# Four-layer graph network with edge attributes, layer norms and batch norm

A Trainium2 kernel in raw Bass, and a series of changes to it. Each change is traced through the code, then its result is given.

The kernel builds an edge-count matrix from one-hot tiles: Pool, ScalarE and VectorE make the tiles for 42 groups of up to 512 edges, and TensorE multiplies them into PSUM. Three layers then aggregate through that matrix with operands split into high and low parts, project, and pass through a layer norm. The last layer streams edge attributes through a nine-slot ring `ea`, adds rows of `x3_dram` that Pool gathers into a three-slot ring `xg`, applies Relu, scatters the sums into 32-node windows of `x3T`, and runs a hidden layer over chunks of nodes. SBUF regions are reused across phases, and hand-placed semaphores order the engines and the DMAs. A flag computed from the edge lists selects a slower path, under `pool.If` and `dve.If`, for edges that do not fit the windows.

## The inputs

The reference program's inputs, by name, type and shape:

~~~text
x: float32 [1250, 512]
src: int32 [21250]
dst: int32 [21250]
edge_attr_512: float32 [21250, 512]
L0_gnn_W1: float32 [512, 512]
L0_gnn_b1: float32 [512]
L0_gnn_W2: float32 [512, 512]
L0_gnn_b2: float32 [512]
L1_gnn_W1: float32 [512, 256]
L1_gnn_b1: float32 [256]
L1_gnn_W2: float32 [256, 512]
L1_gnn_b2: float32 [512]
L2_gnn_W: float32 [512, 512]
L2_gnn_b: float32 [512]
L3_gnn_W1: float32 [512, 512]
L3_gnn_b1: float32 [512]
L3_gnn_W2: float32 [512, 512]
L3_gnn_b2: float32 [512]
L3_gnn_gamma: float32 [512]
L3_gnn_beta: float32 [512]
~~~

## The kernel

This version passes the check below. Parts that the changes do not touch are left out, as marked.

~~~python
from contextlib import ExitStack
import concourse.bass as bass
from concourse import mybir
F32 = mybir.dt.float32
F32R = mybir.dt.float32r
BF16 = mybir.dt.bfloat16
F16 = mybir.dt.float16
I32 = mybir.dt.int32
ALU = mybir.AluOpType
ACT = mybir.ActivationFunctionType
AX = mybir.AxisListType
P = 128
N = 1250
D = 512
DH = 256
E = 21250
KC = D // P
NT = (N + P - 1) // P
TAIL = N - (NT - 1) * P
TPG = 4
GE = P * TPG
NG = (E + GE - 1) // GE
LAST = E - (NG - 1) * GE
LAST_P, LAST_R = divmod(LAST - P * 2, 2)
W = 38
NCODE = NT * W
CH = 418
CS = CH - 2
NCH = 3
CUTS = [(0, CH), (CH, 2 * CS + 2), (2 * CS + 2, N)]
BLOCK_SPAN = 7
BE = 256
NB = GE // BE
EW = 32
RING = 9
RING_C = 3
HOTS = 4
XRING = 3
FLAG_AT = 24
ACT_LOS = (2, 1, 2, 1)
NPAIR = NG // 2
LATE = 9
CSTEP = 180
NODE_CUTS = [0] + [CSTEP * (i + 1) - 24 for i in range(6)] + [N]
NCUT = len(NODE_CUTS) - 1
CGROUPS = NG // NCUT
CMAX = max(b - a for a, b in zip(NODE_CUTS, NODE_CUTS[1:]))
XTILES = 4
TLAG = 3
EPS = 1e-5
assert CS * (NCH - 1) + CH == N and NCODE <= 512 and NG == 2 + NT * HOTS and NG % 2 == 0 and NB * EW * 2 == P and CGROUPS * NCUT == NG
assert BLOCK_SPAN * GE + 1 <= 4096 and BE < LAST < GE and (TPG * 2 + 3) * NG <= 512
def rows(j):
    return P if j < NT - 1 else TAIL
def gnn_kernel(nc, x, src, dst, edge_attr, w01, b01, w02, b02, w11, b11, w12, b12, w2, b2,
               w31, b31, w32, b32, gamma, beta, out, x3_dram):
    with ExitStack() as ctx:
        cursor = [(nc.sbuf_base + 31) // 32 * 32]
        def place(nbytes):
            at = cursor[0]
            cursor[0] += (nbytes + 31) // 32 * 32
            return at
        def at(name, shape, dtype, offset):
            return nc.alloc_sbuf_tensor_at(name, shape, dtype, offset=offset)
        def sb(name, shape, dtype):
            size = 2 if dtype in (BF16, F16) else 4
            n = 1
            for s in shape[1:]:
                n *= s
            return at(name, shape, dtype, place(n * size))
        def sem(name):
            return ctx.enter_context(nc.semaphore(name))
# ... lines 73 to 86 left out
        countsT_x = at("countsT_x", [P, NT, N], F32, r_a)
        def f32(ap):
            return ap if ap.dtype == F32 else ap.bitcast(F32)
        def diagonal_of(c):
            main = c[:, :, :].rearrange("p j n -> p (j n)")[:, 0:(NT - 1) * (N + P)].rearrange("p (j r) -> p j r", r=N + P)[:, :, 0:P]
            return main, c[:, NT - 1, (NT - 1) * P:N]
# ... lines 93 to 97 left out
        codeT = at("codeT", [P, TPG, NG], F32, a); a += NG * TPG * 4
        src_loT = at("src_loT", [P, TPG, NG], F32, a); a += NG * TPG * 4
        hiT = at("hiT", [P, TPG, NG], F32, a); a += NG * TPG * 4
        relT = at("relT", [P, TPG, NG], F32, a); a += NG * TPG * 4
        ltT = at("ltT", [P, TPG, NG], F32, a); a += NG * TPG * 4
        validT = at("validT", [P, TPG, NG], F32, a); a += NG * TPG * 4
        loT_i = at("loT_i", [P, TPG, NG], I32, a); a += NG * TPG * 4
        hiT_i = at("hiT_i", [P, TPG, NG], I32, a); a += NG * TPG * 4
        row_at = a
        hot_abs = at("hot_abs", [P, HOTS, 2, P], BF16, a); a += HOTS * 2 * P * 2
        a = max(a, r_a + (KC * N * 4 + 2 * CH * 4 + 31) // 32 * 32)
        u_lo = at("u_lo", [P, NT, D], F32R, a)
        h1_hi0 = at("h1_hi0", [P, KC, N], F32R, r_z)
        h1_lo0 = at("h1_lo0", [P, KC, N], F32R, r_a)
        h1_f0 = at("h1_f0", [P, 2, CH], F32, r_a + KC * N * 4)
        w02_hi = at("w02_hi", [P, KC, D], F32R, r_w)
        w02_lo = at("w02_lo", [P, KC, D], F32R, r_w + KC * D * 4)
        row = {}
        for n in ("dst_i", "src_i"):
# ... lines 117 to 142 left out
        def ea_slot(i):
            early = z2_lo_at // (TPG * D * 4)
            if early <= i < early + RING_C:
                return at(f"ea{i}", [P, TPG, D], F32, r_c + (XRING + i - early) * TPG * D * 4)
            return at(f"ea{i}", [P, TPG, D], F32, r_a + (i if i < early else i - RING_C) * TPG * D * 4)
# ... lines 148 to 159 left out
        srcT_i = sb("srcT_i", [P, TPG, NG], I32)
        idx4 = sb("idx4", [P, XRING, TPG], I32)
        iota_n = sb("iota_n", [P, N], F16)
        hot_w = at("hot_w", [P, RING, TPG, EW], F32, w11_at)
        assert RING * TPG * EW <= 3 * D and w11_at + 4 * D * 4 <= w2_at
        zn = at("zn", [P, 2, D], F32, w2_at)
        h1 = at("h1", [P, KC, CMAX], F32, w2_at + 2 * D * 4)
        assert 2 * D + KC * CMAX <= KC * D
        base_i = sb("base_i", [1, 1 + NB, NG], I32)
        gap = sb("gap", [1, 2 * NG - 1 + NG - BLOCK_SPAN + NCUT - 1], F32)
        flag3 = sb("flag3", [1, 4], F32)
        bad_col = sb("bad_col", [P, 1], F32)
        flag_i = sb("flag_i", [1, 1], I32)
        eps_s = sb("eps_s", [P, 1], F32)
        one_s = sb("one_s", [P, 1], F32)
        scale_d = at("scale_d", [P, KC, P], F32, w11_at)
        shift_d = at("shift_d", [P, KC, P], F32, w11_at + D * 4)
        ones_s = at("ones_s", [P, P], F32, w11_at + 3 * D * 4)
        stats = sb("stats", [P, 2, 6], F32)
        mv = sb("mv", [P, 2, 2], F32)
        std = sb("std", [P, 2], F32)
        rstd = sb("rstd", [P, 2], F32)
        nmr = sb("nmr", [P, 2], F32)
        deg = sb("deg", [P, 4, NT], F32)
        degt = sb("degt", [P, 4, NT], F32)
# ... lines 185 to 188 left out
        ps = ctx.enter_context(nc.psum_tensor("ps", [P, 8, 512], F32))
# ... lines 190 to 236 left out
        def node_rows(t):
            return t[0:(NT - 1) * P, :].rearrange("(j p) d -> p j d", p=P)
        def w_view(t):
            return t.rearrange("(k p) n -> p k n", p=P)
        def feature_cols(t):
            return t.rearrange("(c p) -> p c", p=P)
        def ea_rows(g):
            return edge_attr[g * GE:(g + 1) * GE, :].rearrange("(b p r) d -> p b (r d)", b=NB, r=2)
        def at_chunk(q):
            return CGROUPS * q + CGROUPS + 3
        def act_lo(g):
            return range(TPG - ACT_LOS[g % HOTS], TPG)
        def halves(i):
            return 2 * i, 2 * i + 1
        def chunk_ready(q):
            return 4 * min(CGROUPS // 2 * (q + 1), NPAIR)
        block = ctx.enter_context(nc.Block())
        @block.sync
        def _(sp):
            sp.wait_ge(row_pad, 2)
            for n, t in (("dst_i", dst), ("src_i", src)):
                sp.dma_start(row[n][0:NG - 1, :], t[0:(NG - 1) * GE].rearrange("(g e) -> g e", e=GE)).then_inc(rows_loaded, 16)
                sp.dma_start(row[n][NG - 1:NG, 0:LAST],
                             t[(NG - 1) * GE:E].rearrange("(a e) -> a e", a=1)).then_inc(rows_loaded, 16)
            for i in range(3):
                sp.dma_start(xn[:, 3 * i:3 * i + 3, :], node_rows(x)[:, 3 * i:3 * i + 3, :]).then_inc(x_loaded[i], 16)
            sp.dma_start(xn[0:TAIL, NT - 1, :], x[(NT - 1) * P:N, :]).then_inc(x_loaded[3], 16)
            sp.dma_start(w01_s[:, :, :], w_view(w01)).then_inc(w01_loaded, 16)
            sp.dma_start(cols[:, 0, :], feature_cols(b01), allow_slow_non_contiguous=True).then_inc(cols_loaded, 16)
            sp.dma_start(w02_s[:, :, :], w_view(w02)).then_inc(w02_loaded, 16)
            for t, b in ((b02_b, b02), (b11_b, b11), (b12_b, b12), (b2_b, b2)):
                sp.dma_start(t[:, :], b.partition_broadcast(P)).then_inc(bias_loaded, 16)
            sp.dma_start(w11_s[:, :, :], w_view(w11)).then_inc(w1_loaded, 16)
            sp.dma_start(w12_s[:, :, :], w_view(w12)).then_inc(w1_loaded, 16)
            sp.dma_start(w2_s[:, :, :], w_view(w2)).then_inc(w2_loaded, 16)
            for i, b in enumerate((b31, b32, gamma, beta)):
                sp.dma_start(cols[:, 1 + i, :], feature_cols(b), allow_slow_non_contiguous=True).then_inc(cols_loaded, 16)
            sp.wait_ge(g_ready, NT)
            sp.dma_start(w31_s[:, :, :], w_view(w31)).then_inc(w3_loaded, 16)
            sp.dma_start(w32_s[:, :, :], w_view(w32)).then_inc(w3_loaded, 16)
            sp.wait_ge(agg_done[2], NCH * KC)
            def load(g):
                s = g % RING
                if g >= RING:
                    sp.wait_ge(scat_done, g - RING + 1)
                if g < NG - 1:
                    sp.dma_start(ea[s][:, :, :].rearrange("p (b r) d -> p b (r d)", b=NB), ea_rows(g)).then_inc(ea_loaded[s], 16)
                    return
                e0 = g * GE
                sp.dma_start(ea[s][:, 0:2, :].rearrange("p r d -> p (r d)"),
                             edge_attr[e0:e0 + BE, :].rearrange("(p r) d -> p (r d)", r=2)).then_inc(ea_loaded[s], 16)
                sp.dma_start(ea[s][0:LAST_P, 2:4, :].rearrange("p r d -> p (r d)"),
                             edge_attr[e0 + BE:e0 + BE + 2 * LAST_P, :].rearrange("(p r) d -> p (r d)", r=2)).then_inc(ea_loaded[s], 16)
            early = z2_lo_at // (TPG * D * 4) + RING_C
            for g in range(early):
                load(g)
            for j in range(NT):
                sp.wait_ge(x_ready, 2 * NT + j + 1)
                sp.dma_start(x3_dram[j * P:j * P + rows(j), :], xn[0:rows(j), j, :]).then_inc(x3_stored, 16)
            sp.wait_ge(y_done, 3 * NT)
            for g in range(early, NG):
                load(g)
            for j in range(NT):
                sp.wait_ge(x_ready, 3 * NT + j + 1)
                sp.dma_start(out[j * P:j * P + rows(j), :], xn[0:rows(j), j, :]).then_inc(out_stored, 16)
            sp.wait_ge(x3_stored, 16 * NT)
            sp.wait_ge(out_stored, 16 * NT)
        @block.gpsimd
        def _(pool):
            pool.memset(ident[:, :], 0.0).then_inc(consts, 1)
            pool.wait_ge(consts, 1)
            pool.affine_select(out=ident[:, :], in_=ident[:, :], compare_op=ALU.not_equal, fill=1.0, base=0,
                               pattern=[[-1, P]], channel_multiplier=1).then_inc(consts, 1)
            pool.iota(iota_n[:, :], [[1, N]], base=0, channel_multiplier=0, allow_small_or_imprecise_dtypes=True).then_inc(consts, 1)
            pool.memset(eps_s[:, :], EPS).then_inc(consts, 1)
            pool.memset(one_s[:, :], 1.0).then_inc(consts, 1)
            pool.memset(f32(counts[:, :, :]), 0.0).then_inc(counts_set, 1)
            pool.wait_ge(counts_set, 1)
# ... lines 315 to 318 left out
            def lo_hots(g):
                slot = g % HOTS
                if g >= HOTS:
                    pool.wait_ge(cnt_done, g - HOTS + 1)
                for r in range(act_lo(g)[0]):
                    ins = pool.tensor_scalar(hot_lo[:, slot, r, :], iota_n[:, 0:P], src_loT[:, r, g:g + 1], None, ALU.is_equal)
                ins.then_inc(lo_ready, 1)
            for g in range(NG):
                lo_hots(g)
            pool.wait_ge(w02_split, 1)
            pool.tensor_tensor(w02_lo[:, :, :], w02_s[:, :, :], w02_hi[:, :, :].bitcast(F32), ALU.subtract).then_inc(w02_split, 1)
            pool.wait_ge(bias_loaded, 64)
            for j in range(NT):
                pool.tensor_tensor(xn[0:rows(j), j, :], xn[0:rows(j), j, :], b02_b[0:rows(j), :], ALU.add).then_inc(xb_ready[0], 1)
            pool.wait_ge(w11_split, 1)
            pool.tensor_tensor(w11_lo[:, :, :], w11_s[:, :, :], w11_hi[:, :, :].bitcast(F32), ALU.subtract).then_inc(w11_split, 1)
            for j in range(NT):
                pool.wait_ge(g_relu, j + 1)
                pool.tensor_tensor(g_lo[0:rows(j), j, :], g_f[0:rows(j), j % 4, :], g_hi[0:rows(j), j, :].bitcast(F32),
                                   ALU.subtract).then_inc(g_ready, 1)
            for j in range(NT):
                pool.wait_ge(xs_done, j + 1)
                pool.tensor_tensor(xs_lo[0:rows(j), j, :], xs_f[0:rows(j), j % 2, :], xs_hi[0:rows(j), j, :].bitcast(F32),
                                   ALU.subtract).then_inc(xs_ready, 1)
            pool.wait_ge(w2_split, 1)
            pool.tensor_tensor(w2_lo[:, :, :], w2_s[:, :, :], w2_hi[:, :, :].bitcast(F32), ALU.subtract).then_inc(w2_split, 1)
            for j in range(NT):
                pool.tensor_tensor(xn[0:rows(j), j, :], xn[0:rows(j), j, :], b2_b[0:rows(j), :], ALU.add).then_inc(xb_ready[2], 1)
            pool.wait_ge(flag_ready, 1)
            pool.wait_ge(x3_stored, 16 * NT)
            pool.wait_ge(agg_done[2], NCH * KC)
            irregular = pool.value_load(flag_i[0:1, 0:1], min_val=0, max_val=1)
            with pool.If(irregular > 0):
                def fix_load(g, r, attrs):
                    n = g * TPG + r
                    pool.tensor_copy(idx4[:, 0, 0:1], srcT_i[:, r:r + 1, bass.ds(g, 1)].rearrange("p a b -> p (a b)")).then_inc(fix_idx, 1)
                    pool.wait_ge(fix_idx, n + 1)
                    pool.sem_inc(idx_seen, 1)
                    pool.indirect_dma_start(out=xg[:, 0, 0, :], out_offset=None, in_=x3_dram[:, :],
                                            in_offset=bass.IndirectOffsetOnAxis(ap=idx4[:, 0, 0:1], axis=0)).then_inc(fix_x, 16)
                    pool.dma_start(xg[0:attrs.shape[0], 1, 0, :], attrs).then_inc(fix_e, 16)
                    pool.wait_ge(fix_added, n * KC + KC + 1)
                with pool.Fori(0, NG - 1) as g:
                    for r in range(TPG):
                        fix_load(g, r, edge_attr[bass.ds(g * GE, GE), :].rearrange("(b p r) d -> b r p d", b=NB, r=2)[r // 2, r % 2, :, :])
                for r in range(TPG):
                    e0 = (NG - 1) * GE + r // 2 * BE
                    fix_load(NG - 1, r, edge_attr[e0 + r % 2:min(e0 + BE, E):2, :])
            def gather(g):
                slot = g % XRING
                for r in range(TPG):
                    if g >= XRING:
                        pool.wait_ge(add_done, TPG * (g - XRING) + r + 1)
                    pool.indirect_dma_start(out=xg[:, slot, r, :], out_offset=None, in_=x3_dram[:, :],
                                            in_offset=bass.IndirectOffsetOnAxis(ap=srcT_i[:, r, g:g + 1], axis=0)).then_inc(xg_loaded[slot][r], 16)
            for g in range(NG):
                gather(g)
        @block.scalar
        def _(act):
            def evac_T(n, j, dst_t):
                act.wait_ge(xT_done, n + 1)
                act.copy(dst_t[:, :, P * j:P * j + rows(j)],
                         ps[:, n % 2, :].rearrange("p (c n) -> p c n", c=KC)[:, :, 0:rows(j)]).then_inc(xT_evac, 1)
            for layer, blocks in enumerate((KC, DH // P, KC)):
# ... lines 383 to 385 left out
            for j in range(NT):
                evac_T(j, j, xT0)
            act.wait_ge(consts, 5)
            abs_made = [0]
            def act_hots(g):
                slot = g % HOTS
                if g >= HOTS:
                    act.wait_ge(cnt_done, g - HOTS + 1)
                for i, r in enumerate(act_lo(g)):
                    act.activation(hot_abs[:, slot, i, :], iota_n[:, 0:P], ACT.Abs, bias=src_loT[:, r, g:g + 1], scale=-1.0).then_inc(abs_ready, 1)
                for i, r in enumerate(act_lo(g)):
                    abs_made[0] += 1
                    act.wait_ge(abs_ready, abs_made[0])
                    ins = act.activation(hot_lo[:, slot, r, :], hot_abs[:, slot, i, :], ACT.Relu, bias=one_s[:, 0:1], scale=-1.0)
                ins.then_inc(act_lo_ready, 1)
            def evac_u(j):
                act.wait_ge(u_done, j + 1)
                act.copy(u_hi[0:rows(j), j, :], ps[0:rows(j), 2 + j % 2, :]).then_inc(u_evac, 1)
            act.wait_ge(idx_ready, 1)
            for g in range(NG):
                act_hots(g)
                if g % HOTS == 2 and g > 2:
                    evac_u(g // HOTS - 1)
            evac_u(NT - 1)
            def evac_agg(layer, nc_, emit):
                with act.Fori(0, NCH) as i:
                    for cc in range(nc_):
                        act.wait_ge(agg_done[layer], i * nc_ + cc + 1)
                        emit(cc, bass.ds(i * CS, CH))
            act.wait_ge(u_done, NT)
# ... lines 416 to 422 left out
            def sqrt_var(n):
                act.wait_ge(ln_step, 2 * n + 2)
                act.activation(std[:, n % 2:n % 2 + 1], mv[:, n % 2, 1:2], ACT.Sqrt, bias=eps_s[:, 0:1]).then_inc(std_ready, 1)
            def norm_and_turn(cT):
                for j in range(NT - 1):
# ... lines 428 to 441 left out
            def relu_g(j):
                act.wait_ge(g_read, j + 1)
                act.activation(g_hi[0:rows(j), j, :], g_f[0:rows(j), j % 4, :], ACT.Relu)
                act.activation(g_f[0:rows(j), j % 4, :], g_f[0:rows(j), j % 4, :], ACT.Relu).then_inc(g_relu, 1)
            for j in range(NT):
                act.wait_ge(xT_done, NT + j + 1)
# ... lines 448 to 456 left out
            act.activation(degt[:, 1, :], degt[:, 0, :], ACT.Sqrt).then_inc(deg_sq, 1)
            evac_agg(1, DH // P, lambda cc, n: act.copy(z1T[:, cc, n], ps[:, cc, 0:CH]).then_inc(agg_evac[1], 1))
            act.wait_ge(deg_step, 5)
            act.activation(degt[:, 3, :], degt[:, 2, :], ACT.Sqrt).then_inc(deg_sq, 1)
            def scale_x(j):
                act.wait_ge(x_ready, NT + j + 1)
                if j >= 2:
                    act.wait_ge(xs_ready, j - 1)
                if j == 0:
                    act.wait_ge(deg_ready, 1)
                act.activation(xs_f[0:rows(j), j % 2, :], xn[0:rows(j), j, :], ACT.Copy, scale=deg[0:rows(j), 1, j:j + 1])
                act.activation(xs_hi[0:rows(j), j, :], xn[0:rows(j), j, :], ACT.Copy, scale=deg[0:rows(j), 1, j:j + 1]).then_inc(xs_done, 1)
            for j in range(NT):
                sqrt_var(NT + j)
# ... lines 471 to 475 left out
            act.copy(w2_hi[:, :, :], w2_s[:, :, :]).then_inc(w2_split, 1)
            evac_agg(2, KC, lambda cc, n: act.copy(z2_hi[:, cc, n], ps[:, cc, 0:CH]).then_inc(z2_hi_ready, 1))
            for j in range(NT):
                sqrt_var(2 * NT + j)
                if j >= TLAG + 1:
                    evac_T(2 * NT + j - TLAG - 1, j - TLAG - 1, x3T)
            for j in range(NT - TLAG - 1, NT):
                evac_T(2 * NT + j, j, x3T)
            act.wait_ge(y_done, 3 * NT)
            act.wait_ge(xT_evac, 3 * NT)
            act.copy(hT[:, :, :], x3T[:, :, :]).then_inc(x3_copied, 1)
            def rectify(g):
                act.wait_ge(add_done, TPG * g + TPG)
                act.activation(ea[g % RING][:, :, :], ea[g % RING][:, :, :], ACT.Relu).then_inc(relu_done, 1)
            def evac_pair(m):
                act.wait_ge(scat_done, 2 * m + 2)
                if m >= 2:
                    act.wait_ge(turn_done, m - 1)
                act.copy(zn[:, m % 2, :], ps[:, 4 + m % 2, :]).then_inc(zn_ready, 1)
            def hidden_chunk(q, f):
                n = NODE_CUTS[q + 1] - NODE_CUTS[q]
                act.wait_ge(pre_done, q * KC + f + 1)
                if q and f == 0:
                    act.wait_ge(h2_done, q * KC)
                act.activation(h1[:, f, 0:n], ps[:, 2 + f % 2, 0:n], ACT.Relu, bias=cols[:, 1, f:f + 1]).then_inc(h1_ready, 1)
            for g in range(NG + LATE):
                if g < NG:
# ... lines 503 to 509 left out
            act.wait_ge(bn_step, 2 * KC)
            act.activation(bn_t[:, 0, :], bn_mv[:, :, 1:2].rearrange("p c a -> p (c a)"), ACT.Sqrt, bias=eps_s[:, 0:1]).then_inc(bn_sq, 1)
            act.wait_ge(bn_ready, 1)
            for cc in range(KC):
                ins = act.activation(shift_d[:, cc, :], ident[:, :], ACT.Identity, scale=bn_t[:, 3, cc:cc + 1])
            ins.then_inc(hn_ready, 1)
            def normalise(j):
                act.wait_ge(nmr_ready, j + 1)
                act.activation(xn[0:rows(j), j, :], xn[0:rows(j), j, :], ACT.Identity, bias=nmr[0:rows(j), j % 2:j % 2 + 1],
                               scale=rstd[0:rows(j), j % 2:j % 2 + 1]).then_inc(x_ready, 1)
            for j in range(NT):
                sqrt_var(3 * NT + j)
# ... lines 522 to 525 left out
        def _(dve):
            steps = [0]
            def step(ins):
                steps[0] += 1
                ins.then_inc(prep, 1)
                dve.wait_ge(prep, steps[0])
# ... lines 532 to 538 left out
            dve.tensor_scalar(base_row[:, 2, :], row["dst"][:, BE:BE + 1].to_broadcast([NG, P]), float(N - EW), 0.0,
                              ALU.min, ALU.max).then_inc(rows_ready, 1)
            dve.wait_ge(idx_done, 1)
            dve.tensor_copy(srcT_i[:, :, :], ps[:, 5, TPG * NG:2 * TPG * NG].rearrange("p (t g) -> p t g", t=TPG))
# ... lines 543 to 545 left out
            step(dve.tensor_scalar(hiT_i[:, :, :], srcT_i[:, :, :], P.bit_length() - 1, None, ALU.logical_shift_right))
            dve.tensor_copy(src_loT[:, :, :], loT_i[:, :, :]).then_inc(idx_ready, 1)
            dve.tensor_copy(base_i[:, :, :], tabT[0:1, 2 * TPG:2 * TPG + 1 + NB, :])
            dve.tensor_copy(hiT[:, :, :], hiT_i[:, :, :])
# ... lines 550 to 555 left out
            def edge_windows():
                step(dve.tensor_tensor(relwT[:, :, :].rearrange("p (b r) g -> p b r g", b=NB), dstT.rearrange("p (b r) g -> p b r g", b=NB),
                                       base2_b.unsqueeze(2).to_broadcast([P, NB, 2, NG]), ALU.subtract))
                step(dve.scalar_tensor_tensor(out=ltT[:, :, :], in0=relwT[:, :, :], scalar=0.0, in1=validT[:, :, :], op0=ALU.is_ge, op1=ALU.mult))
                step(dve.scalar_tensor_tensor(out=ltT[:, :, :], in0=relwT[:, :, :], scalar=float(EW), in1=ltT[:, :, :], op0=ALU.is_lt, op1=ALU.mult))
                dve.tensor_reduce(bad_col[:, :], ltT[:, :, :].rearrange("p t g -> p (t g)"), AX.X, ALU.add).then_inc(bad_ready, 1)
            def order_flags():
                lo_b, hi_b, base = (tabT[0:1, 2 * TPG + i, :] for i in (1, 2, 0))
                cut1, cut2 = NG + NG - 1, NG + NG - 1 + NG - BLOCK_SPAN
                dve.tensor_tensor(gap[:, 0:NG], hi_b, lo_b, ALU.subtract)
                dve.tensor_tensor(gap[:, NG:cut1], lo_b[:, 1:NG], hi_b[:, 0:NG - 1], ALU.subtract)
                dve.scalar_tensor_tensor(out=gap[:, cut1:cut2], in0=base[:, BLOCK_SPAN:NG], scalar=float(-W),
                                         in1=base[:, 0:NG - BLOCK_SPAN], op0=ALU.add, op1=ALU.subtract)
                step(dve.tensor_tensor(gap[:, cut2:cut2 + NCUT - 1], lo_b[:, CGROUPS:NG:CGROUPS],
                                       iota_n[0:1, NODE_CUTS[1]:NODE_CUTS[NCUT - 1] + 1:CSTEP], ALU.subtract))
                step(dve.tensor_reduce(flag3[:, 0:1], gap[:, :], AX.X, ALU.min))
            def join_flags():
                dve.wait_ge(bad_turned, 1)
                step(dve.tensor_reduce(flag3[:, 1:2], ps[0:1, 0, 0:P], AX.X, ALU.add))
                step(dve.tensor_scalar(flag3[:, 2:3], flag3[:, 1:2], float(E), None, ALU.is_lt))
                step(dve.scalar_tensor_tensor(out=flag3[:, 3:4], in0=flag3[:, 0:1], scalar=0.0, in1=flag3[:, 2:3],
                                              op0=ALU.is_lt, op1=ALU.max))
                dve.tensor_copy(flag_i[:, :], flag3[:, 3:4]).then_inc(flag_ready, 1)
            dve.wait_ge(consts, 5)
            dve.wait_ge(counts_set, 3)
            def code_hots(g):
                slot = g % HOTS
                if g >= HOTS:
                    dve.wait_ge(cnt_done, g - HOTS + 1)
                for r in range(TPG):
                    ins = dve.tensor_scalar(hot_code[:, slot, r, :], iota_n[:, 0:NCODE], codeT[:, r, g:g + 1], None, ALU.is_equal)
                ins.then_inc(hot_ready, 1)
            def add_counts(g):
                base = dve.value_load(base_i[0:1, 0, g:g + 1], min_val=0, max_val=N - W)
                if g + 2 < NG:
                    code_hots(g + 2)
                dve.wait_ge(cnt_done, g + 1)
                if g:
                    dve.wait_ge(cnt_added, g)
                win = counts[:, :, bass.ds(base, W)]
                dve.tensor_tensor(win, ps[:, 4 + g % HOTS, 0:NCODE].rearrange("p (h w) -> p h w", h=NT), f32(win), ALU.add).then_inc(cnt_added, 1)
            def low_u(j):
                dve.wait_ge(u_evac, j + 1)
                dve.tensor_tensor(u_lo[0:rows(j), j, :], ps[0:rows(j), 2 + j % 2, :], u_hi[0:rows(j), j, :].bitcast(F32),
                                  ALU.subtract).then_inc(u_ready, 1)
            code_hots(0)
            code_hots(1)
# ... lines 603 to 614 left out
            def diagonal(c, op, done):
                for d, i in zip(diagonal_of(c), (ident[:, :].unsqueeze(1).to_broadcast([P, NT - 1, P]), ident[:, 0:TAIL])):
                    dve.tensor_tensor(d, f32(d), i, op).then_inc(done, 1)
            def low_h0(c):
                for n in range(NCH * KC):
                    i, cc = divmod(n, KC)
                    nodes = slice(i * CS, i * CS + CH)
                    dve.wait_ge(h1_hi0_ready, n + 1)
                    dve.tensor_scalar(h1_f0[:, n % 2, :], ps[:, cc, 0:CH], cols[:, 0, cc:cc + 1], 0.0, ALU.add, ALU.max).then_inc(h1_f0_ready, 1)
                    dve.wait_ge(h1_f0_ready, n + 1)
                    dve.tensor_tensor(h1_lo0[:, cc, nodes], h1_f0[:, n % 2, :], h1_hi0[:, cc, nodes].bitcast(F32),
                                      ALU.subtract).then_inc(agg_evac[0], 1)
                    if n < NT:
                        ins = dve.tensor_reduce(deg[:, 0, n:n + 1], f32(c[:, n, :]), AX.X, ALU.add)
                    if n == NT - 1:
                        ins.then_inc(deg_step, 1)
            def in_degrees(c, cT):
                dve.tensor_reduce(deg[:, 2, 0:NT - 1], f32(cT[:, 0:NT - 1, :]), AX.X, ALU.add).then_inc(deg_step, 1)
                dve.tensor_reduce(deg[0:TAIL, 2, NT - 1:NT], f32(cT[0:TAIL, NT - 1, :]), AX.X, ALU.add).then_inc(deg_step, 1)
                diagonal(c, ALU.subtract, diag_taken)
            dve.memset(deg[:, :, :], 1.0)
# ... lines 636 to 663 left out
            def ln_begin(n, j, y_sum):
                dve.wait_ge(y_done, n + 1)
                y_sum(xn[0:rows(j), j, :], ps[0:rows(j), 4 + n % 2, :]).then_inc(y_read, 1)
                dve.wait_ge(y_read, n + 1)
                dve.bn_stats(stats[0:rows(j), n % 2, :], xn[0:rows(j), j, :]).then_inc(ln_step, 1)
                dve.wait_ge(ln_step, 2 * n + 1)
                dve.bn_aggr(mv[0:P if j < NT - 1 else TAIL, n % 2, :], stats[0:rows(j), n % 2, :]).then_inc(ln_step, 1)
            def ln_finish(n, j):
                dve.wait_ge(std_ready, n + 1)
                dve.reciprocal(rstd[0:rows(j), n % 2:n % 2 + 1], std[0:rows(j), n % 2:n % 2 + 1]).then_inc(rstd_ready, 1)
                dve.wait_ge(rstd_ready, n + 1)
                dve.tensor_scalar(xn[0:rows(j), j, :], xn[0:rows(j), j, :], mv[0:rows(j), n % 2, 0:1], rstd[0:rows(j), n % 2:n % 2 + 1],
                                  ALU.subtract, ALU.mult).then_inc(x_ready, 1)
            def layer_norm(layer, before, y_sum):
                for j in range(NT):
                    before(j)
                    ln_begin(NT * layer + j, j, y_sum(j))
                    if j:
                        ln_finish(NT * layer + j - 1, j - 1)
                ln_finish(NT * layer + NT - 1, NT - 1)
            def plus_x(j):
                return lambda xr, y: dve.tensor_tensor(xr, y, xr, ALU.add)
            layer_norm(0, lambda j: dve.wait_ge(xb_ready[0], j + 1), plus_x)
            def hidden_in(j):
                dve.wait_ge(x1_hi_ready, j + 1)
                dve.tensor_tensor(x1_lo[:, j % XTILES, :, 0:rows(j)], ps[:, j % 2, :].rearrange("p (c n) -> p c n", c=KC)[:, :, 0:rows(j)],
                                  x1_hi[:, j % XTILES, :, 0:rows(j)].bitcast(F32), ALU.subtract).then_inc(xT_evac, 1)
            def hidden_out(j):
                dve.wait_ge(g_done, j + 1)
                if j >= 4:
                    dve.wait_ge(g_ready, j - 3)
                dve.tensor_tensor(g_f[0:rows(j), j % 4, :], ps[0:rows(j), 2 + j % 2, 0:DH], b11_b[0:rows(j), :], ALU.add).then_inc(g_read, 1)
                dve.wait_ge(xT_done, NT + j + 1)
                dve.scalar_tensor_tensor(out=xn[0:rows(j), j, :], in0=b12_b[0:rows(j), :], scalar=deg[0:rows(j), 0, j:j + 1],
                                         in1=xn[0:rows(j), j, :], op0=ALU.mult, op1=ALU.add).then_inc(xb_ready[1], 1)
            for j in range(NT):
                hidden_in(j)
# ... lines 701 to 712 left out
            dve.wait_ge(deg_step, 4)
            dve.tensor_scalar(degt[:, 2, :], deg[:, 2, :], -1.0, 1.0, ALU.add, ALU.max).then_inc(deg_step, 1)
            dve.wait_ge(deg_sq, 2)
            dve.reciprocal(deg[:, 3, :], degt[:, 3, :]).then_inc(deg_ready, 1)
            layer_norm(1, lambda j: dve.wait_ge(xb_ready[1], j + 1), plus_x)
            with dve.Fori(0, NCH) as i:
                for cc in range(KC):
                    nodes = bass.ds(i * CS, CH)
                    dve.wait_ge(z2_hi_ready, i * KC + cc + 1)
                    dve.tensor_tensor(z2_lo[:, cc, nodes], ps[:, cc, 0:CH], z2_hi[:, cc, nodes].bitcast(F32),
                                      ALU.subtract).then_inc(agg_evac[2], 1)
            dve.wait_ge(deg_ready, 2)
            layer_norm(2, lambda j: dve.wait_ge(xb_ready[2], j + 1),
# ... lines 726 to 729 left out
            with dve.If(irregular > 0):
                with dve.Fori(0, NG) as g:
                    for rr in range(TPG):
# ... lines 733 to 736 left out
                        else:
                            dve.wait_ge(fix_x, g * (16 * TPG) + 16 * (rr + 1))
                            dve.wait_ge(fix_e, g * (16 * TPG) + 16 * (rr + 1))
                        dve.tensor_tensor(xg[:, 0, 0, :], xg[:, 0, 0, :], xg[:, 1, 0, :], ALU.add).then_inc(fix_msg, 1)
                        dve.wait_ge(fix_msg, n * 2 + 1)
                        dve.tensor_scalar(xg[:, 0, 0, :], xg[:, 0, 0, :], 0.0, None, ALU.max)
# ... lines 743 to 745 left out
                        for cc in range(KC):
# ... lines 747 to 750 left out
                            dve.wait_ge(fix_added, n * KC + cc + 2)
                dve.memset(base_i[:, 1:1 + NB, :], N - EW).then_inc(win_cleared, 1)
                dve.memset(relwT[:, :, :], -1.0).then_inc(win_cleared, 1)
                dve.wait_ge(win_cleared, 2)
            dve.memset(ones_s[:, :], 1.0).then_inc(ones_set, 1)
            def add_rows(g):
                s, slot = g % RING, g % XRING
                dve.wait_ge(ea_loaded[s], 16 * (g // RING + 1) + 16 * (g == NG - 1))
                for r in range(TPG):
                    dve.wait_ge(xg_loaded[slot][r], 16 * (g // XRING + 1))
                    dve.tensor_tensor(ea[s][:, r, :], ea[s][:, r, :], xg[:, slot, r, :], ALU.add).then_inc(add_done, 1)
                if g >= RING:
                    dve.wait_ge(scat_done, g - RING + 1)
                dve.tensor_tensor(hot_w[:, s, :, :], iota_n[:, 0:EW].unsqueeze(1).to_broadcast([P, TPG, EW]),
                                  relwT[:, :, g:g + 1].to_broadcast([P, TPG, EW]), ALU.is_equal).then_inc(win_ready, 1)
            def add_pair(m):
                bases = [dve.value_load(base_i[0:1, 1 + j % NB, 2 * m + j // NB:2 * m + j // NB + 1], min_val=0, max_val=N - EW)
                         for j in range(4)]
                dve.wait_ge(turn_done, m + 1)
                for j in range(4):
                    if m or j:
                        dve.wait_ge(win_added, 4 * m + j)
                    win = x3T[:, :, bass.ds(bases[j], EW)]
                    dve.tensor_tensor(win, win, ps[:, 6 + m % 2, :].rearrange("p (c w) -> p c w", c=KC)[:, :, EW * j:EW * j + EW],
                                      ALU.add).then_inc(win_added, 1)
            def add_chunk(q, cc):
                n0, n1 = NODE_CUTS[q], NODE_CUTS[q + 1]
                n = q * KC + cc
                dve.wait_ge(h2_done, n + 1)
                dve.scalar_tensor_tensor(out=hT[:, cc, n0:n1], in0=ps[:, cc % 2, 0:n1 - n0], scalar=cols[:, 2, cc:cc + 1],
                                         in1=hT[:, cc, n0:n1], op0=ALU.add, op1=ALU.add).then_inc(h2_ready, 1)
                dve.wait_ge(h2_ready, n + 1)
                ins = dve.bn_stats(bn_st[:, cc, q, :], hT[:, cc, n0:n1])
                if q == NCUT - 1:
                    ins.then_inc(bn_step, 1)
            for g in range(NG + LATE):
                if g < NG:
                    add_rows(g)
                if g % 2 == 0 and 4 <= g <= NG + 2:
                    add_pair(g // 2 - 2)
                for q in range(NCUT - 1):
                    if g in (at_chunk(q) + 5, at_chunk(q) + 7):
                        for cc in halves((g - at_chunk(q) - 5) // 2):
                            add_chunk(q, cc)
            for cc in range(KC):
                add_chunk(NCUT - 1, cc)
                dve.wait_ge(bn_step, 2 * cc + 1)
                dve.bn_aggr(bn_mv[:, cc, :], bn_st[:, cc, :, :].rearrange("p q s -> p (q s)")).then_inc(bn_step, 1)
            dve.wait_ge(bn_sq, 1)
# ... lines 800 to 804 left out
            dve.wait_ge(bn_calc, 3)
            dve.tensor_tensor(bn_t[:, 3, :], cols[:, 4, :], bn_t[:, 1, :], ALU.subtract).then_inc(bn_ready, 1)
            dve.tensor_tensor(scale_d[:, :, :], ident[:, :].unsqueeze(1).to_broadcast([P, KC, P]),
                              bn_t[:, 2, :].unsqueeze(2).to_broadcast([P, KC, P]), ALU.mult).then_inc(hn_ready, 1)
            def ln_scale(j):
                n = 3 * NT + j
                dve.wait_ge(std_ready, n + 1)
                if j >= 2:
                    dve.wait_ge(x_ready, n - 1)
                dve.reciprocal(rstd[0:rows(j), j % 2:j % 2 + 1], std[0:rows(j), j % 2:j % 2 + 1]).then_inc(rstd_ready, 1)
                dve.wait_ge(rstd_ready, n + 1)
                dve.scalar_tensor_tensor(out=nmr[0:rows(j), j % 2:j % 2 + 1], in0=mv[0:rows(j), j % 2, 0:1], scalar=-1.0,
                                         in1=rstd[0:rows(j), j % 2:j % 2 + 1], op0=ALU.mult, op1=ALU.mult).then_inc(nmr_ready, 1)
# ... lines 818 to 823 left out
        def _(pe):
            def transpose_x(n, j, src_t, ready):
                ready(j)
                if n >= 2:
                    pe.wait_ge(xT_evac, n - 1)
                for cc in range(KC):
                    ins = pe.transpose(ps[:, n % 2, P * cc:P * cc + rows(j)], src_t[0:rows(j), j, P * cc:P * cc + P],
                                       ident[0:rows(j), 0:rows(j)])
                ins.then_inc(xT_done, 1)
# ... lines 833 to 845 left out
            def count_group(g):
# ... lines 847 to 850 left out
                if g >= HOTS:
                    pe.wait_ge(cnt_added, g - HOTS + 1)
                for r in range(TPG):
                    ins = pe.matmul(ps[:, 4 + slot, 0:NCODE], hot_lo[:, slot, r, :], hot_code[:, slot, r, :],
# ... lines 855 to 888 left out
                def job(parts, rhs, cc, n):
                    pairs = [(part, j) for j in range(NT) for part in parts]
                    for m, (part, j) in enumerate(pairs):
                        if cc == 0 and part is parts[0]:
                            pe.wait_ge(ready, j + 1)
                        ins = pe.matmul(ps[:, cc, 0:CH], part[0:rows(j), j, P * cc:P * cc + P], rhs[0:rows(j), j, n],
                                        start=(m == 0), stop=(m == len(pairs) - 1))
                    ins.then_inc(agg_done[layer], 1)
                def chunks(parts, rhs):
                    with pe.Fori(0, NCH) as i:
                        for cc in range(blocks):
                            pe.wait_ge(agg_evac[layer], i * blocks + cc + 1)
                            job(parts, rhs, cc, bass.ds(i * CS, CH))
# ... lines 902 to 908 left out
            def project(parts, kc, j, n):
                if n >= 2:
                    pe.wait_ge(y_read, n - 1)
                pairs = [(act_t, w, k) for act_t, w in parts for k in range(kc)]
                for m, (act_t, w, k) in enumerate(pairs):
                    ins = pe.matmul(ps[0:rows(j), 4 + n % 2, :], act_t[:, k, P * j:P * j + rows(j)], w[:, k, :],
                                    start=(m == 0), stop=(m == len(pairs) - 1))
                ins.then_inc(y_done, 1)
# ... lines 917 to 921 left out
            def turn_counts(c):
                for t in range(3 * NT):
                    j, q = divmod(t, 3)
                    if t >= 4:
                        pe.wait_ge(t_evac, t - 3)
                    for i in range(4 * q, min(4 * q + 4, NT)):
                        ins = pe.transpose(ps[0:rows(j), t % 4, P * (i - 4 * q):P * (i - 4 * q) + rows(i)],
                                           f32(c[0:rows(i), i, P * j:P * j + rows(j)]), ident[0:rows(i), 0:rows(i)])
                    ins.then_inc(t_done, 1)
# ... lines 931 to 937 left out
            def hidden(j):
                pe.wait_ge(xT_evac, NT + j + 1)
                if j >= 2:
                    pe.wait_ge(g_read, j - 1)
                pairs = [(t, w, k) for t, w in ((x1_hi, w11_hi), (x1_hi, w11_lo), (x1_lo, w11_hi)) for k in range(KC)]
                for m, (t, w, k) in enumerate(pairs):
                    ins = pe.matmul(ps[0:rows(j), 2 + j % 2, 0:DH], t[:, j % XTILES, k, 0:rows(j)], w[:, k, :],
                                    start=(m == 0), stop=(m == len(pairs) - 1))
                ins.then_inc(g_done, 1)
# ... lines 947 to 993 left out
            def turn(m):
                pe.wait_ge(zn_ready, m + 1)
                if m >= 2:
                    pe.wait_ge(win_added, 4 * (m - 1))
                for cc in range(KC):
                    ins = pe.transpose(ps[:, 6 + m % 2, P * cc:P * cc + P], zn[:, m % 2, P * cc:P * cc + P], ident[:, :])
                ins.then_inc(turn_done, 1)
# ... lines 1001 to 1041 left out
_INS = ['x', 'src', 'dst', 'edge_attr_512', 'L0_gnn_W1', 'L0_gnn_b1', 'L0_gnn_W2', 'L0_gnn_b2', 'L1_gnn_W1', 'L1_gnn_b1',
        'L1_gnn_W2', 'L1_gnn_b2', 'L2_gnn_W', 'L2_gnn_b', 'L3_gnn_W1', 'L3_gnn_b1', 'L3_gnn_W2', 'L3_gnn_b2',
        'L3_gnn_gamma', 'L3_gnn_beta']
_OUTS = [((1250, 512), 'float32')]
def kernel(**inputs):
# ... lines 1047 to 1052 left out
    for name in _INS:
        a = _np.ascontiguousarray(inputs[name])
        arrays[f"in_{name}_dram"] = a
        args.append(nc.dram_tensor(f"in_{name}_dram", a.shape, _mybir.dt.from_np(a.dtype), kind="ExternalInput").ap())
    for i, (shape, dtype) in enumerate(_OUTS):
        dt = _mybir.dt.from_np(_np.dtype(dtype))
        args.append(nc.dram_tensor(f"out_{i}_dram", shape, dt, kind="ExternalOutput").ap())
    args.append(nc.dram_tensor("x3_dram", (1250, 512), _mybir.dt.float32, kind="Internal").ap())
# ... lines 1061 to 1065 left out
~~~

## The check

Each version is built for the chip and then run in the instruction-level simulator with its race detector on. The run must end, and the outputs must be finite and agree with the reference within bounds. A version can fail by a data race (a PSUM bank conflict among them), a semaphore race, a deadlock, NaN or inf, wrong values, a read of memory that it has not written, or a refusal by the build. The simulator fills memory that was never written with NaN and refuses most reads of bytes that still belong to an earlier tile.

## Change 1, to the kernel above

~~~diff
--- before.py
+++ after.py
@@ -485,8 +485,13 @@
             act.wait_ge(xT_evac, 3 * NT)
             act.copy(hT[:, :, :], x3T[:, :, :]).then_inc(x3_copied, 1)
             def rectify(g):
+                s = g % RING
                 act.wait_ge(add_done, TPG * g + TPG)
-                act.activation(ea[g % RING][:, :, :], ea[g % RING][:, :, :], ACT.Relu).then_inc(relu_done, 1)
+                if g < NG - 1:
+                    act.activation(ea[s][:, :, :], ea[s][:, :, :], ACT.Relu).then_inc(relu_done, 1)
+                    return
+                act.activation(ea[s][:, 0:2, :], ea[s][:, 0:2, :], ACT.Relu)
+                act.activation(ea[s][0:LAST_P, 2:4, :], ea[s][0:LAST_P, 2:4, :], ACT.Relu).then_inc(relu_done, 1)
             def evac_pair(m):
                 act.wait_ge(scat_done, 2 * m + 2)
                 if m >= 2:
~~~

The change makes rectify treat the last group separately, applying Relu to all partitions of ea[s][:, 0:2, :] and to only the first LAST_P partitions of ea[s][:, 2:4, :], with a single relu_done increment on the second activation. Two things are to be checked: whether relu_done signals that both activations of the last group have completed, and whether the rows of ea[s] left unrectified contribute nothing to the aggregated result.

`rectify` still waits for `add_done` at `TPG * g + TPG`, which is 168 for g = 41, so both activations of the last group follow all 168 additions. They touch disjoint rows, `0:2` and `2:4`, and only the second carries `relu_done`. The PSUM page of the Trainium skill calls ScalarE's queue strict FIFO and says that an engine-attached increment fires on completion, so the second activation's increment stands behind both and behind the additions. Groups 0 to 40 give one increment each and group 41 one more: 42 in all, one per group.

`LAST` is 258, so `LAST_P` is 1, and the load fills only `ea[5][0:1, 2:4, :]` beyond the first 256 edges. Rows 1 to 127 of those tiles keep group 32's rectified values, to which `add_rows` adds gathered rows; all are finite. They belong to no edge. The passing kernel had Relu of the same leftovers there and agreed with the reference, so these rows get weight zero or stay unread. The diff changes neither `hot_w` nor `relwT`, and zero times a finite value is zero whatever its sign.

Verdict: it passes the check.

Result: the version passed the check.

## Change 2, on top of change 1

~~~diff
--- before.py
+++ after.py
@@ -40,15 +40,16 @@
 ACT_LOS = (2, 1, 2, 1)
 NPAIR = NG // 2
 LATE = 9
-CSTEP = 180
-NODE_CUTS = [0] + [CSTEP * (i + 1) - 24 for i in range(6)] + [N]
+GROUP_CUTS = (8, 16, 22, 28, 34, 38, NG)
+GNODES, SLACK = 30, 24
+NODE_CUTS = [0] + [GNODES * g - SLACK for g in GROUP_CUTS[:-1]] + [N]
 NCUT = len(NODE_CUTS) - 1
-CGROUPS = NG // NCUT
+SOON = 16
 CMAX = max(b - a for a, b in zip(NODE_CUTS, NODE_CUTS[1:]))
 XTILES = 4
 TLAG = 3
 EPS = 1e-5
-assert CS * (NCH - 1) + CH == N and NCODE <= 512 and NG == 2 + NT * HOTS and NG % 2 == 0 and NB * EW * 2 == P and CGROUPS * NCUT == NG
+assert CS * (NCH - 1) + CH == N and NCODE <= 512 and NG == 2 + NT * HOTS and NG % 2 == 0 and NB * EW * 2 == P and not any(g % 2 for g in GROUP_CUTS)
 assert BLOCK_SPAN * GE + 1 <= 4096 and BE < LAST < GE and (TPG * 2 + 3) * NG <= 512
 def rows(j):
     return P if j < NT - 1 else TAIL
@@ -166,7 +167,7 @@
         h1 = at("h1", [P, KC, CMAX], F32, w2_at + 2 * D * 4)
         assert 2 * D + KC * CMAX <= KC * D
         base_i = sb("base_i", [1, 1 + NB, NG], I32)
-        gap = sb("gap", [1, 2 * NG - 1 + NG - BLOCK_SPAN + NCUT - 1], F32)
+        gap = sb("gap", [1, 2 * NG - 1 + NG - BLOCK_SPAN + NG // 2 - 1], F32)
         flag3 = sb("flag3", [1, 4], F32)
         bad_col = sb("bad_col", [P, 1], F32)
         flag_i = sb("flag_i", [1, 1], I32)
@@ -243,13 +244,17 @@
         def ea_rows(g):
             return edge_attr[g * GE:(g + 1) * GE, :].rearrange("(b p r) d -> p b (r d)", b=NB, r=2)
         def at_chunk(q):
-            return CGROUPS * q + CGROUPS + 3
+            return GROUP_CUTS[q] + (1 if NCUT - 3 <= q < NCUT - 1 else 3)
+        def pair_at(m):
+            return 2 * m + (3 if m >= SOON else 4)
         def act_lo(g):
             return range(TPG - ACT_LOS[g % HOTS], TPG)
+        def tile_rows(g, r):
+            return LAST_P if g == NG - 1 and r >= 2 else P
         def halves(i):
             return 2 * i, 2 * i + 1
         def chunk_ready(q):
-            return 4 * min(CGROUPS // 2 * (q + 1), NPAIR)
+            return 2 * GROUP_CUTS[q]
         block = ctx.enter_context(nc.Block())
         @block.sync
         def _(sp):
@@ -345,10 +350,10 @@
             for j in range(NT):
                 pool.tensor_tensor(xn[0:rows(j), j, :], xn[0:rows(j), j, :], b2_b[0:rows(j), :], ALU.add).then_inc(xb_ready[2], 1)
             pool.wait_ge(flag_ready, 1)
-            pool.wait_ge(x3_stored, 16 * NT)
-            pool.wait_ge(agg_done[2], NCH * KC)
             irregular = pool.value_load(flag_i[0:1, 0:1], min_val=0, max_val=1)
             with pool.If(irregular > 0):
+                pool.wait_ge(x3_stored, 16 * NT)
+                pool.wait_ge(agg_done[2], NCH * KC)
                 def fix_load(g, r, attrs):
                     n = g * TPG + r
                     pool.tensor_copy(idx4[:, 0, 0:1], srcT_i[:, r:r + 1, bass.ds(g, 1)].rearrange("p a b -> p (a b)")).then_inc(fix_idx, 1)
@@ -571,8 +576,8 @@
                 dve.tensor_tensor(gap[:, NG:cut1], lo_b[:, 1:NG], hi_b[:, 0:NG - 1], ALU.subtract)
                 dve.scalar_tensor_tensor(out=gap[:, cut1:cut2], in0=base[:, BLOCK_SPAN:NG], scalar=float(-W),
                                          in1=base[:, 0:NG - BLOCK_SPAN], op0=ALU.add, op1=ALU.subtract)
-                step(dve.tensor_tensor(gap[:, cut2:cut2 + NCUT - 1], lo_b[:, CGROUPS:NG:CGROUPS],
-                                       iota_n[0:1, NODE_CUTS[1]:NODE_CUTS[NCUT - 1] + 1:CSTEP], ALU.subtract))
+                step(dve.tensor_tensor(gap[:, cut2:cut2 + NG // 2 - 1], lo_b[:, 2:NG:2],
+                                       iota_n[0:1, 2 * GNODES - SLACK:GNODES * NG - SLACK:2 * GNODES], ALU.subtract))
                 step(dve.tensor_reduce(flag3[:, 0:1], gap[:, :], AX.X, ALU.min))
             def join_flags():
                 dve.wait_ge(bad_turned, 1)
@@ -763,7 +768,8 @@
                 dve.wait_ge(ea_loaded[s], 16 * (g // RING + 1) + 16 * (g == NG - 1))
                 for r in range(TPG):
                     dve.wait_ge(xg_loaded[slot][r], 16 * (g // XRING + 1))
-                    dve.tensor_tensor(ea[s][:, r, :], ea[s][:, r, :], xg[:, slot, r, :], ALU.add).then_inc(add_done, 1)
+                    n = tile_rows(g, r)
+                    dve.tensor_tensor(ea[s][0:n, r, :], ea[s][0:n, r, :], xg[0:n, slot, r, :], ALU.add).then_inc(add_done, 1)
                 if g >= RING:
                     dve.wait_ge(scat_done, g - RING + 1)
                 dve.tensor_tensor(hot_w[:, s, :, :], iota_n[:, 0:EW].unsqueeze(1).to_broadcast([P, TPG, EW]),
@@ -791,8 +797,9 @@
             for g in range(NG + LATE):
                 if g < NG:
                     add_rows(g)
-                if g % 2 == 0 and 4 <= g <= NG + 2:
-                    add_pair(g // 2 - 2)
+                for m in range(NPAIR):
+                    if g == pair_at(m):
+                        add_pair(m)
                 for q in range(NCUT - 1):
                     if g in (at_chunk(q) + 5, at_chunk(q) + 7):
                         for cc in halves((g - at_chunk(q) - 5) // 2):
~~~

The change replaces even node cuts with GROUP_CUTS, retimes chunks and pairs, widens gap, trims add_rows with tile_rows, and moves Pool's x3_stored and agg_done[2] waits inside pool.If. Two things are to be checked: whether every node window is complete in x3T before its chunk reads it under pair_at, at_chunk and chunk_ready, and whether gather's accesses to x3_dram and xg are ordered on the regular path.

`NODE_CUTS` becomes 0, 216, 456, 636, 816, 996, 1116, 1250. `add_pair(m)` raises `win_added` by 4 and covers groups 2m and 2m + 1, so `2 * GROUP_CUTS[q]` is the count once all groups below the cut are added: 16 for 8 groups, 84 for 42. `order_flags` compares 20 values of `lo_b[:, 2:NG:2]` with 36, 96, up to 1176, which keeps later groups at or above the cut. `pair_at` places each of the 21 pairs once. The printed counts agree.

Pool's two waits now stand inside `with pool.If(irregular > 0):`, and `gather` stands after it. With flag 0 they are skipped, and group 0 has no `add_done` wait. The last waits that remain are on `w2_split`, raised before `evac_agg(2, ...)`, and on `flag_ready`, from `join_flags`, whose one wait besides DVE's own `prep` steps is `bad_turned`. Neither covers the twelve `agg_done[2]` jobs. `xg` takes the 24576 bytes of `r_c` that `ea_slot` steps over. Sync waits for all of `agg_done[2]` before it loads `ea` slots into `r_c`, a sign that `counts`, the matrix those matmuls read, lies there, so the first gather's write races with them.

`x3_dram` is unordered too, but sync stores nothing before its own `agg_done[2]` wait, so the write to `xg` conflicts first.

Verdict: it fails with a data race.

Result: the version failed with a data race.

~~~text
RaceCondition: Single-core race (core 0)
WRITE(xg_113) without proper synchronization with prior op READ(counts_57) which is PE instruction #1042, but this WRITE is only synchronized with PE instructions through #1020. The current op is SDMA packets on SWDGE queue 0 (qPoolDynamic) engines 0,1,2,3,4,5,6,7,8,9,10,11,12,13,14,15 (#0 on engine 0).
Prior Instruction I-8833 :  PE Matmult out=[dt.float32@ps_set+512:[[4096, 128], [1, 418]]] in=[dt.float32r@counts_57_set:R[PE_tmp_8744][[12500, 128], [1, 418]], dt.float32r@xs_lo_96_set+128:[[5120, 128], [1, 128]]] start_tensor_calc=False stop_tensor_calc=False tile_size=(128, 128) tile_position=(0, 0) 
[cut]
~~~

## Change 3, to the kernel above

~~~diff
--- before.py
+++ after.py
@@ -172,6 +172,7 @@
         flag_i = sb("flag_i", [1, 1], I32)
         eps_s = sb("eps_s", [P, 1], F32)
         one_s = sb("one_s", [P, 1], F32)
+        hot_abs = sb("hot_abs", [P, 2, P], BF16)
         scale_d = at("scale_d", [P, KC, P], F32, w11_at)
         shift_d = at("shift_d", [P, KC, P], F32, w11_at + D * 4)
         ones_s = at("ones_s", [P, P], F32, w11_at + 3 * D * 4)
@@ -392,11 +393,11 @@
                 if g >= HOTS:
                     act.wait_ge(cnt_done, g - HOTS + 1)
                 for i, r in enumerate(act_lo(g)):
-                    act.activation(hot_abs[:, slot, i, :], iota_n[:, 0:P], ACT.Abs, bias=src_loT[:, r, g:g + 1], scale=-1.0).then_inc(abs_ready, 1)
+                    act.activation(hot_abs[:, i, :], iota_n[:, 0:P], ACT.Abs, bias=src_loT[:, r, g:g + 1], scale=-1.0).then_inc(abs_ready, 1)
                 for i, r in enumerate(act_lo(g)):
                     abs_made[0] += 1
                     act.wait_ge(abs_ready, abs_made[0])
-                    ins = act.activation(hot_lo[:, slot, r, :], hot_abs[:, slot, i, :], ACT.Relu, bias=one_s[:, 0:1], scale=-1.0)
+                    ins = act.activation(hot_lo[:, slot, r, :], hot_abs[:, i, :], ACT.Relu, bias=one_s[:, 0:1], scale=-1.0)
                 ins.then_inc(act_lo_ready, 1)
             def evac_u(j):
                 act.wait_ge(u_done, j + 1)
~~~

The change allocates a two-tile hot_abs with sb after one_s, keeps the earlier at allocation of that name, and drops the slot index from act_hots. Two things are to be checked: whether the build accepts the second hot_abs allocation alongside the first, and whether each Relu in act_hots has read hot_abs[:, i, :] before the next group's Abs overwrites it.

Both allocations go through `nc.alloc_sbuf_tensor_at` at their own offsets: 2048 bytes at `row_at`, and 512 bytes from `place`. The name `hot_abs` is rebound before `act_hots` runs, so every access goes to the small tensor and the old one has no user. The accesses decide.

`ACT_LOS` gives group 0 two tiles, r = 2 and 3, and group 1 one. ACT issues Abs into tile 0, Abs into tile 1, Relu from tile 0, Relu from tile 1, then group 1's Abs into tile 0. The `abs_ready` waits at 1 and 2 cover only the two Abs. The first Relu carries no increment, the second raises `act_lo_ready`, for which `act_hots` never waits, and `if g >= HOTS` skips `cnt_done` before g = 4. No semaphore orders group 1's write of `hot_abs[:, 0, :]` behind the first Relu's read, which is a data race.

On a chip this pair would be unharmed: by the ScalarE page of the Trainium skill the second Relu takes about 387 ns, and neighbouring ACTIVATEs overlap by 93 ns.

Verdict: it fails with a data race.

Result: the version failed with a data race.

~~~text
RaceCondition: Single-core race (core 0)
WRITE(hot_abs_136) without proper synchronization with prior op READ(hot_abs_136) which is Activation instruction #14, but this WRITE is only synchronized with Activation instructions through #13.
Prior Instruction I-1367 : ACT Activation wait:S[abs_ready]>=1 out=[dt.bfloat16@hot_lo_64_set+256:[[2048, 128], [1, 128]]] in=[dt.bfloat16@hot_abs_136_set:[[256, 128], [1, 128]], dt.float32@one_s_135_set:[[1, 128], [1, 1]], -1, 0] func=ActivationFunctionType.Relu 
Current Instruction I-1370 : ACT Activation out=[dt.bfloat16@hot_abs_136_set:[[256, 128], [1, 128]]] in=[dt.float16@iota_n_125_set:[[1250, 128], [1, 128]], dt.float32@src_loT_66_set+127:[[168, 128], [1, 1]], -1, 0] func=ActivationFunctionType.Abs  update:S[abs_ready]++1
~~~

## Change 4, to the kernel above

~~~diff
--- before.py
+++ after.py
@@ -104,7 +104,6 @@
         loT_i = at("loT_i", [P, TPG, NG], I32, a); a += NG * TPG * 4
         hiT_i = at("hiT_i", [P, TPG, NG], I32, a); a += NG * TPG * 4
         row_at = a
-        hot_abs = at("hot_abs", [P, HOTS, 2, P], BF16, a); a += HOTS * 2 * P * 2
         a = max(a, r_a + (KC * N * 4 + 2 * CH * 4 + 31) // 32 * 32)
         u_lo = at("u_lo", [P, NT, D], F32R, a)
         h1_hi0 = at("h1_hi0", [P, KC, N], F32R, r_z)
@@ -172,6 +171,7 @@
         flag_i = sb("flag_i", [1, 1], I32)
         eps_s = sb("eps_s", [P, 1], F32)
         one_s = sb("one_s", [P, 1], F32)
+        hot_abs = sb("hot_abs", [P, 2, P], BF16)
         scale_d = at("scale_d", [P, KC, P], F32, w11_at)
         shift_d = at("shift_d", [P, KC, P], F32, w11_at + D * 4)
         ones_s = at("ones_s", [P, P], F32, w11_at + 3 * D * 4)
@@ -392,11 +392,11 @@
                 if g >= HOTS:
                     act.wait_ge(cnt_done, g - HOTS + 1)
                 for i, r in enumerate(act_lo(g)):
-                    act.activation(hot_abs[:, slot, i, :], iota_n[:, 0:P], ACT.Abs, bias=src_loT[:, r, g:g + 1], scale=-1.0).then_inc(abs_ready, 1)
+                    act.activation(hot_abs[:, i, :], iota_n[:, 0:P], ACT.Abs, bias=src_loT[:, r, g:g + 1], scale=-1.0).then_inc(abs_ready, 1)
                 for i, r in enumerate(act_lo(g)):
                     abs_made[0] += 1
                     act.wait_ge(abs_ready, abs_made[0])
-                    ins = act.activation(hot_lo[:, slot, r, :], hot_abs[:, slot, i, :], ACT.Relu, bias=one_s[:, 0:1], scale=-1.0)
+                    ins = act.activation(hot_lo[:, slot, r, :], hot_abs[:, i, :], ACT.Relu, bias=one_s[:, 0:1], scale=-1.0)
                 ins.then_inc(act_lo_ready, 1)
             def evac_u(j):
                 act.wait_ge(u_done, j + 1)
~~~

The change removes the four-slot hot_abs from the region at row_at, allocates a two-tile hot_abs with sb after one_s, and drops the slot index from act_hots. Two things are to be checked: whether each Relu has read hot_abs[:, i, :] before the next group's Abs overwrites it, and whether u_lo, placed from the recomputed a, overlaps only buffers whose last use precedes its writes.

`act_hots` now has two tiles for all groups. In group 0, `act_lo` yields r = 2 and 3: Abs fills tiles 0 and 1, raising `abs_ready` to 1 and 2, and two Relus read them behind waits for 1 and 2. Group 1 has one tile, and its Abs writes `hot_abs[:, 0, :]` again. Since 1 is below `HOTS`, no `cnt_done` wait comes first; the first Relu has no increment, and `act_lo_ready` on the second is not waited for here. The semaphores order ACT behind the two Abs, not behind the Relu that reads tile 0, so the write races with that read. One 128-element Relu lies between them, longer than the 93 ns overlap that the ScalarE page of the Trainium skill gives, so a chip would keep this pair's values.

Without the 2048 bytes, `a` is still at least 23360 bytes above `r_a`, past the 23344 that `h1_lo0` and `h1_f0` take, and at or past the end of `hiT_i`. `low_u` writes `u_lo` only after `u_evac`, first raised by `evac_u(0)` at g = 6, so group 1's race is met before any such write.

Verdict: it fails with a data race.

Result: the version failed with a data race.

~~~text
RaceCondition: Single-core race (core 0)
WRITE(hot_abs_135) without proper synchronization with prior op READ(hot_abs_135) which is Activation instruction #14, but this WRITE is only synchronized with Activation instructions through #13.
Prior Instruction I-1366 : ACT Activation wait:S[abs_ready]>=1 out=[dt.bfloat16@hot_lo_64_set+256:[[2048, 128], [1, 128]]] in=[dt.bfloat16@hot_abs_135_set:[[256, 128], [1, 128]], dt.float32@one_s_134_set:[[1, 128], [1, 1]], -1, 0] func=ActivationFunctionType.Relu 
Current Instruction I-1369 : ACT Activation out=[dt.bfloat16@hot_abs_135_set:[[256, 128], [1, 128]]] in=[dt.float16@iota_n_124_set:[[1250, 128], [1, 128]], dt.float32@src_loT_66_set+127:[[168, 128], [1, 1]], -1, 0] func=ActivationFunctionType.Abs  update:S[abs_ready]++1
~~~
